# A change to a kernel

A Trainium2 kernel in raw Bass for eight cores. Each change is traced through the code before it is run; then its result is given, and at the end why.

## The inputs

From the reference program:

~~~python
kernel_name = 'mk_xattn_seq_d2_seqx_r8_3f70e7'
~~~

The reference program's inputs, by name, type and shape, before any split over the cores:

~~~text
x: float32 [32, 64, 256]
ctx_1024: float32 [32, 64, 128]
pos_1xS: int32 [1, 64]
mask_BxS_ik0: int32 [32, 64]
L0_xattn_W_mem: float32 [256, 128]
L0_xattn_W_gate: float32 [256, 512]
L0_xattn_b_gate: float32 [256]
L0_xattn_norm_w: float32 [256]
L1_xattn_ln_in_w: float32 [256]
L1_xattn_ln_post_attn_w: float32 [256]
L1_xattn_ln_post_cross_w: float32 [256]
L1_xattn_v_qkv: float32 [256, 768]
L1_xattn_l_qkv: float32 [256, 768]
L1_xattn_v_dense: float32 [256, 256]
L1_xattn_l_dense: float32 [256, 256]
L1_xattn_cq_w: float32 [256, 128]
L1_xattn_ckv_w: float32 [128, 256]
L1_xattn_cdense_w: float32 [128, 256]
L1_xattn_v_gate: float32 [256, 688]
L1_xattn_v_up: float32 [256, 688]
L1_xattn_v_down: float32 [688, 256]
L1_xattn_l_gate: float32 [256, 688]
L1_xattn_l_up: float32 [256, 688]
L1_xattn_l_down: float32 [688, 256]
~~~

## The kernel

This version passes the check below. Parts that the changes do not touch are left out, as marked.

~~~python
from contextlib import ExitStack
import concourse.bass as bass
from concourse import mybir
F32 = mybir.dt.float32
F32R = mybir.dt.float32r
I32 = mybir.dt.int32
ALU = mybir.AluOpType
ACT = mybir.ActivationFunctionType
AX_X = mybir.AxisListType.X
P = 128
B, S, D, C = 32, 64, 256, 128
CORES = 8
TOK = B * S // CORES
NT = TOK // P
KD = D // P
E = 2
HEADS = 16
HD, CHD = D // HEADS, C // HEADS
PAIRS = HEADS // 2
INNER = 688
FULL = INNER // P
LEFT = INNER - FULL * P
UP_LEFT = 64
UNITS = FULL + 1
EPS = 1e-6
MASKED = -1e30
VB, CVB = 2 * HD + 2, 2 * CHD + 2
GU = FULL * 2 * P + UP_LEFT + LEFT
QKV = 3 * D
STAGE = 2 * QKV
RING = 3
HALF = FULL * 2 * D // 2
EPS_COL = D
AT_LN = P + S + 8
AT_TRIG = AT_LN + 3 * KD
AT_POS = AT_TRIG + 2 * HD
AT_MASK = AT_POS + S
FIXED = AT_MASK + 2 * NT
def build_program(nc, a, out):
    with ExitStack() as ctx:
        def sb(name, shape, dt=F32):
            return ctx.enter_context(nc.sbuf_tensor(name, shape, dt))
        def sem(name):
            return ctx.enter_context(nc.semaphore(name))
        def sems(name, n):
            return [sem(f"{name}{k}") for k in range(n)]
# ... lines 47 to 53 left out
        with (nc.sbuf_tensor("xw", [P, KD * C + KD * TOK], F32) as xw,
              nc.sbuf_tensor("cx", [P, TOK + 2 * C], F32) as cx,
              nc.sbuf_tensor("w_l0", [P, KD * D + 2 * D], F32) as w_l0,
              nc.sbuf_tensor("q0", [P, TOK], F32) as q0,
              nc.sbuf_tensor("p0", [P, 2, P], F32) as p0,
              nc.sbuf_tensor("am", [P, TOK], F32) as am,
              nc.sbuf_tensor("xn", [P, NT * D + D], F32) as xn):
            pass
        HB = 3
        hb = sb("hb", [P, HB, TOK])
        h_hi, h_lo = sb("h_hi", [P, UNITS, TOK], F32R), sb("h_lo", [P, UNITS, TOK], F32R)
        up_left = sb("up_left", [LEFT, TOK])
        t_hi, t_lo = sb("t_hi", [P, KD, E, TOK], F32R), sb("t_lo", [P, KD, E, TOK], F32R)
        f = sb("f", [P, NT, D + 1])
        res = sb("res", [P, NT, D + 1])
# ... lines 69 to 71 left out
        kblk = sb("kblk", [P, NT, 2, 2, P])
        vblk = sb("vblk", [P, NT, 2, PAIRS, VB])
        ckblk = sb("ckblk", [P, 4, TOK])
        cvblk = sb("cvblk", [P, NT, 2, PAIRS, CVB])
        ctx_n = sb("ctx_n", [P, NT, D])
        ctx_hi, ctx_lo = sb("ctx_hi", [P, NT, KD, P], F32R), sb("ctx_lo", [P, NT, KD, P], F32R)
# ... lines 78 to 84 left out
        fixed = gxf[:, KD * D:]
        ident, causal, consts = fixed[:, 0:P], fixed[:, P:P + S], fixed[:, P + S:P + S + 8]
        ln = fixed[:, AT_LN:AT_LN + 3 * KD].rearrange("p (n k) -> p n k", n=3)
        trig_tab = fixed[0:S, AT_TRIG:AT_TRIG + 2 * HD]
        pos_i = fixed[0:S, AT_POS:AT_POS + S].bitcast(I32)
        mask_in = fixed[:, AT_MASK:AT_MASK + 2 * NT].bitcast(I32).rearrange("p (n t) -> p n t", n=2)
# ... lines 91 to 94 left out
        pos_f, pos_neg = sb("pos_f", [S, S]), sb("pos_neg", [S, S])
        onehot = sb("onehot", [S, 2, S])
        trig, trig_s = sb("trig", [P, 2, HD]), sb("trig_s", [P, NT, 2, HD])
        top0, sum0 = sb("top0", [P, NT]), sb("sum0", [P, 2, NT])
        top = sb("top", [P, NT, 2, 8])
        inv = sb("inv", [P, NT, PAIRS, 2])
        mean_sq, rms = sb("mean_sq", [P, 4, NT]), sb("rms", [P, 4, NT])
        both, minus_half = sb("both", [P, NT]), sb("minus_half", [P, 1])
        idle = sb("idle", [P, 2 * P], F32R)
        ps = ctx.enter_context(nc.psum_tensor("ps", [P, 8, 512], F32))
        w_mem, x_t = xw[:, 0:KD * C], xw[:, KD * C:].rearrange("p (k n) -> p k n", k=KD)
        c_t, c_tok = cx[:, 0:TOK], cx[:, TOK:].rearrange("p (b c) -> p b c", b=2)
        w_gate_m = w_l0[:, 0:KD * D]
        w_gate_x = gxf[:, 0:KD * D]
        w_ctx = w_l0[:, KD * D:]
        x_tok, norm0 = xn[:, 0:NT * D].rearrange("p (t d) -> p t d", t=NT), xn[:, NT * D:]
        at_cq, at_cdense = 2 * C, 2 * C + KD * C
        w_ckv, w_cq = w_late[:, 0:2 * C], w_late[:, at_cq:at_cdense]
        w_cdense, ln_mlp = w_late[:, at_cdense:at_cdense + D], w_late[:, at_cdense + D:]
        def SC(t, c):
            return 4 * t + c
        def G(t):
            return 4 * t + 2
        def H(t):
            return 4 * t + 3
        def unit_bank(n):
            return SC(n // 2 % NT, n % 2)
        SC0, P0T, GM_CK, TRIG_CV, Q0 = SC(0, 0), SC(0, 1), SC(1, 0), SC(1, 1), H(1)
        def tile(t):
            return slice(t * P, (t + 1) * P)
        def inner(n):
            return slice(0, P if n < FULL else LEFT)
        chunks = [(a["w_qkv"][k], P, E * QKV, qkv_hi[:, k].rearrange("p e n -> p (e n)"),
                   qkv_lo[:, k].rearrange("p e n -> p (e n)")) for k in range(KD)]
        chunks += [(a["w_dense"], P, KD * E * D, dense_hi[:, :, :].rearrange("p k n -> p (k n)"),
                    dense_lo[:, :, :].rearrange("p k n -> p (k n)"))]
        chunks += [(a["w_gu"][k, e], P, GU, gu_hi[:, k, e], gu_lo[:, k, e])
                   for k in range(KD) for e in range(E)]
        FLAT = FULL * E * D
        dh, dl = (w[:, 0:FULL].rearrange("p n c -> p (n c)") for w in (down_hi, down_lo))
# ... lines 135 to 137 left out
        DENSE_CHUNK, GU_CHUNKS = KD, KD + 1 + KD * E
        def lo_splits(n):
            return len([m for m in range(KD, n + 1) if m % RING == n % RING])
# ... lines 141 to 143 left out
        stored = sem("stored")
        w_hi_r, w_lo_r = sems("w_hi_r", len(chunks)), sems("w_lo_r", RING)
        qkv_hi_v, qkv_lo_r = sem("qkv_hi_v"), sem("qkv_lo_r")
        zeroed, filled, scale_r, cq_w_r = sem("zeroed"), sem("filled"), sem("scale_r"), sem("cq_w_r")
        pos_done, trig_mm, trig_r, gm_mm, gm_r = (sem(n) for n in "pos_done trig_mm trig_r gm_mm gm_r".split())
        mask_set, is1, pick_v, picks, half_r, diag_r = (
            sem(n) for n in "mask_set is1 pick_v picks half_r diag_r".split())
        ck_mm, ck_r, cv_r = sem("ck_mm"), sem("ck_r"), sem("cv_r")
        idle_set = sem("idle_set")
        q0_mm, q0_r, sc0_mm, top0_r, low0_r, exp0_r, sum0_r, inv0_r, p0_r = (
# ... lines 154 to 159 left out
        trigs_r, rope_parts, q_rope, k_rope, qt_mm, kt_mm, qt_r, kb_r = (
            sem(n) for n in "trigs_r rope_parts q_rope k_rope qt_mm kt_mm qt_r kb_r".split())
        strip_mm = sems("strip_mm", 2)
        s_mm, top_r, low_r, exp_r, pt_mm, pt_r = (sems(n, 2) for n in "s_mm top_r low_r exp_r pt_mm pt_r".split())
        pv_mm, inv_r, ctx_r = sems("pv_mm", 2), sems("inv_r", 2), sems("ctx_r", 2)
        ctxt_mm, ctx_hi_r, ctx_lo_r, dense_mm, x2_v, x2_r = (
            sem(n) for n in "ctxt_mm ctx_hi_r ctx_lo_r dense_mm x2_v x2_r".split())
# ... lines 167 to 172 left out
        def f32(ap):
            return ap.bitcast(F32)
        block = ctx.enter_context(nc.Block())
        @block.sync
        def _(sp):
            def load_chunk(n):
                src, rows, cols = chunks[n][:3]
                if n >= RING:
                    if n - RING < KD:
                        sp.wait_ge(qkv_lo_r, E * (n - RING + 1))
                    else:
                        sp.wait_ge(w_lo_r[n % RING], lo_splits(n - RING))
                sp.dma_start(stage[0:rows, n % RING, 0:cols], src).then_inc(raw_in[n % RING], 16)
            sp.dma_start(xw[:, :], a["xw"]).then_inc(xw_in, 16)
            sp.dma_start(cx[:, :], a["cx"]).then_inc(cx_in, 16)
            sp.dma_start(gxf[:, :], a["gxf"]).then_inc(gxf_in, 16)
            sp.dma_start(w_l0[:, 0:KD * D + D], a["w_gate_m"]).then_inc(gate_m_in, 16)
            sp.dma_start(b_row[:, :], a["b_gate"]).then_inc(b_in, 16)
            load_chunk(0)
# ... lines 192 to 201 left out
        def _(act):
            def copy(out_, in_, scale=1.0):
                return act.activation(out_, in_, ACT.Copy, scale=scale)
            def split_expert(n, e):
                act.wait_ge(raw_in[n % RING], 16 * (n // RING + 1))
                copy(qkv_hi[:, n, e, :], stage[:, n % RING, e * QKV:(e + 1) * QKV]).then_inc(w_hi_r[n], 1)
            def split_chunk(n):
                _, rows, cols, hi, _ = chunks[n]
                act.wait_ge(raw_in[n % RING], 16 * (n // RING + 1))
                copy(hi, stage[0:rows, n % RING, 0:cols]).then_inc(w_hi_r[n], 1)
            def squares(n, t):
                return (sm[:, t, 0, :], sm[:, t, 1, :], kblk[:, t].rearrange("p m e n -> p (m e n)"),
                        vblk[:, t].rearrange("p b h c -> p (b h c)"))[n]
            def mean_square(n, t, x, width):
                act.activation(squares(n, t)[:, 0:width], x[:, t, 0:width],
                               ACT.Square, scale=float(D) ** -0.5,
                               accum_out=mean_sq[:, n, t:t + 1]).then_inc(sq_r[n], 1)
            def ck_blocks():
                for m in range(4):
                    last = copy(ckblk[:, m, :], ps[:, GM_CK, 0:TOK], consts[:, 2 + m:3 + m])
                last.then_inc(ck_r, 1)
            def cv_blocks():
                cv = ps[:, TRIG_CV, 0:TOK].rearrange("p (t h e c) -> p t h e c", t=NT, h=PAIRS, e=2)
                for b in range(2):
                    for e in range(2):
                        last = copy(cvblk[64 * e:64 * e + 64, :, b, :, e * CHD:(e + 1) * CHD],
                                    cv[64 * b:64 * b + 64, :, :, e, :])
                last.then_inc(cv_r, 1)
            def gate(t):
                act.wait_ge(mcz_mm, t + 1)
                act.activation(f[:, t, 0:D], ps[:, G(t), D:2 * D], ACT.Tanh, scale=0.5).then_inc(tanh_r, 1)
            def squares_f(t):
                act.wait_ge(fused, t + 1)
                mean_square(0, t, f, D + 1)
            def squares_g(t):
                act.wait_ge(g_r, t + 1)
                mean_square(1, t, res, D)
            def split_ft(t):
                act.wait_ge(ft_mm, t + 1)
                for k in range(KD):
                    copy(t_hi[:, k, :, tile(t)], ps[:, H(t), k * E * P:(k + 1) * E * P].rearrange("p (e n) -> p e n", e=E),
                         qkv_scale[:, k:k + 1]).then_inc(ft_hi, 1)
            def trig_scale(t):
                act.wait_ge(rms_r[1], t + 1)
                copy(trig_s[:, t], trig[:, :, :], rms[:, 1, t:t + 1]).then_inc(trigs_r, 1)
            def residual(t):
                act.wait_ge(rms_r[0], t + 1)
                copy(res[:, t, 0:D], res[:, t, 0:D], rms[:, 0, t:t + 1]).then_inc(x1_r, 1)
            def values_out(t):
                act.wait_ge(v_mm, t + 1)
                act.wait_ge(rms_r[1], t + 1)
                copy(v_tok[:, t, :], ps[:, H(t), 0:D], rms[:, 1, t:t + 1]).then_inc(v_r, 1)
            def fill_vblk(t):
                act.wait_ge(v_r, t + 1)
                v = v_tok[:, t, :].rearrange("p (h e c) -> p h e c", h=PAIRS, e=2)
                for b in range(2):
                    for e in range(2):
                        last = copy(vblk[64 * e:64 * e + 64, t, b, :, e * HD:(e + 1) * HD], v[64 * b:64 * b + 64, :, e, :])
                last.then_inc(vb_r, 1)
            def q_out(t):
                act.wait_ge(qt_mm, t + 1)
                copy(q_t[:, t, :, :], ps[:, G(t), 0:2 * P]).then_inc(qt_r, 1)
            def probs(t, k, c):
                act.wait_ge(low_r[k], 2 * t + c + 1)
                if k == 1:
                    act.wait_ge(rms_r[2], t + 1)
                x = sm[:, t, c, :]
                act.activation(x, x, ACT.Exp, scale=float(HD) ** -0.5 if k == 0 else rms[:, 2, t:t + 1]
                               ).then_inc(exp_r[k], 1)
            def probs_t_out(t, k, c):
                act.wait_ge(pt_mm[k], 2 * t + c + 1)
                copy(sm[:, t, c, :], ps[:, SC(t, c), :]).then_inc(pt_r[k], 1)
            def ctx_t_out(t):
                act.wait_ge(ctxt_mm, t + 1)
                copy(ctx_hi[:, t], ps[:, G(t), 0:D].rearrange("p (k n) -> p k n", k=KD)).then_inc(ctx_hi_r, 1)
            def squares_x2(t):
                act.wait_ge(x2_r, t + 1)
                mean_square(2, t, res, D + 1)
            def x2_t_out(t):
                act.wait_ge(x2t_mm, t + 1)
                copy(x2_t[:, t], ps[:, G(t), 0:D]).then_inc(x2t_r, 1)
            def cq_out(t):
                act.wait_ge(cq_mm, t + 1)
                copy(cq_t[:, t, :], ps[:, G(t), 2 * P:3 * P], float(CHD) ** -0.5).then_inc(cq_r, 1)
            def cctx_t_out(t):
                act.wait_ge(cctxt_mm, t + 1)
                copy(cctx_t[:, t, :], ps[:, G(t), 3 * P:4 * P]).then_inc(cctxt_r, 1)
            def squares_x3(t):
                act.wait_ge(cd_mm, t + 1)
                act.activation(squares(3, t)[:, 0:D + 1], ps[:, H(t), 0:D + 1], ACT.Square, scale=float(D) ** -0.5,
                               accum_out=mean_sq[:, 3, t:t + 1]).then_inc(sq_r[3], 1)
            def mi_high(t):
                act.wait_ge(mi_r, t + 1)
                act.wait_ge(rms_r[3], t + 1)
                copy(mi_hi[:, t, :], f[:, t, 0:D], rms[:, 3, t:t + 1]).then_inc(mi_hi_r, 1)
            def mi_high_out(t):
                act.wait_ge(mit_hi_mm, t + 1)
                copy(t_hi[:, :, :, tile(t)], ps[:, G(t), :].rearrange("p (k e n) -> p k e n", k=KD, e=E)
                     ).then_inc(mit_hi_r, 1)
            def tanh_unit(n):
                act.wait_ge(gu_mm, n + 1)
                if n >= HB:
                    act.wait_ge(h_lo_r, n + 1 - HB)
                r = inner(n)
                if n == FULL:
                    copy(up_left[:, :], ps[UP_LEFT:UP_LEFT + LEFT, unit_bank(n), 0:TOK])
                act.activation(hb[r, n % HB, :], ps[r, unit_bank(n), 0:TOK], ACT.Tanh, scale=0.5).then_inc(th_r, 1)
            def split_h(n):
                act.wait_ge(h_r, n + 1)
                r = inner(n)
                copy(h_hi[r, n, :], hb[r, n % HB, :]).then_inc(h_hi_r, 1)
            act.preload_act_table(ACT.Exp)
            act.wait_ge(q0_mm, 1)
            copy(q0[:, :], ps[:, Q0, 0:TOK], float(D) ** -0.5).then_inc(q0_r, 1)
            act.wait_ge(low0_r, 1)
            act.activation(p0[:, 0, :], p0[:, 0, :], ACT.Exp).then_inc(exp0_r, 1)
            act.wait_ge(gm_mm, 1)
            copy(w_ctx[:, D:2 * D], ps[:, GM_CK, 0:D]).then_inc(gm_r, 1)
            act.wait_ge(p0t_mm, 1)
            copy(p0[:, 1, :], ps[:, P0T, 0:P]).then_inc(p0t_r, 1)
            for t in range(NT):
                act.wait_ge(am_mm, t + 1)
                copy(am[:, tile(t)], ps[:, H(t), 0:P]).then_inc(am_r, 1)
            split_expert(0, 1)
            split_expert(1, 0)
            gate(0)
            split_expert(1, 1)
            act.wait_ge(scale_r, 1)
            split_ft(0)
            gate(1)
            act.wait_ge(trig_mm, 1)
            copy(trig[:, :, :], ps[:, TRIG_CV, 0:2 * HD]).then_inc(trig_r, 1)
            squares_f(0)
            squares_g(0)
            split_ft(1)
            squares_f(1)
            squares_g(1)
            copy(ident_r[:, :], ident)
            copy(causal_r[:, :], causal).then_inc(mask_set, 1)
            split_chunk(2)
            trig_scale(0)
            values_out(0)
            fill_vblk(0)
            q_out(0)
            act.wait_ge(ck_mm, 1)
            ck_blocks()
            act.wait_ge(filled, 1)
            cv_blocks()
            trig_scale(1)
            values_out(1)
            split_chunk(3)
            fill_vblk(1)
            residual(0)
            residual(1)
            q_out(1)
            split_chunk(4)
            probs(0, 0, 0)
            split_chunk(5)
            probs(0, 0, 1)
            probs_t_out(0, 0, 0)
            probs(1, 0, 0)
            probs_t_out(0, 0, 1)
            probs(1, 0, 1)
            probs_t_out(1, 0, 0)
            probs_t_out(1, 0, 1)
            split_chunk(6)
            ctx_t_out(0)
            ctx_t_out(1)
            split_chunk(7)
            squares_x2(0)
            split_chunk(8)
            x2_t_out(0)
            squares_x2(1)
            cq_out(0)
            x2_t_out(1)
            cq_out(1)
            probs(0, 1, 0)
            split_chunk(9)
            probs(0, 1, 1)
            probs_t_out(0, 1, 0)
            probs(1, 1, 0)
# ... lines 383 to 393 left out
            mi_high_out(1)
            for n in range(UNITS + 1):
                if n < UNITS:
                    tanh_unit(n)
                if n > 0:
                    split_h(n - 1)
        @block.vector
        def _(dve):
            def split_hi(n, e):
                dve.wait_ge(raw_in[n % RING], 16 * (n // RING + 1))
                dve.tensor_copy(qkv_hi[:, n, e, :], stage[:, n % RING, e * QKV:(e + 1) * QKV]).then_inc(qkv_hi_v, 1)
            def split_lo(n, e):
                if n == 0 and e == 0:
                    dve.wait_ge(qkv_hi_v, 1)
                else:
                    dve.wait_ge(w_hi_r[n], 1 if n == 0 else e + 1)
                dve.tensor_tensor(qkv_lo[:, n, e, :], stage[:, n % RING, e * QKV:(e + 1) * QKV], f32(qkv_hi[:, n, e, :]),
                                  ALU.subtract).then_inc(qkv_lo_r, 1)
            def lo_part(out_, full, hi_part):
                return dve.tensor_tensor(out_, full, f32(hi_part), ALU.subtract)
            def weighted_sum(out_, in0, factor, in1):
                return dve.scalar_tensor_tensor(out=out_, in0=in0, scalar=factor, in1=in1, op0=ALU.mult, op1=ALU.add)
            def positions():
                dve.wait_ge(gxf_in, 16)
                dve.tensor_copy(pos_f[:, :], pos_i).then_inc(pos_done, 1)
                dve.wait_ge(pos_done, 1)
                dve.tensor_scalar(pos_neg[:, :], pos_f[:, :], 0.0, float(S), ALU.is_lt, ALU.mult).then_inc(pos_done, 1)
                dve.wait_ge(pos_done, 2)
                dve.tensor_tensor(pos_f[:, :], pos_f[:, :], pos_neg[:, :], ALU.add).then_inc(pos_done, 1)
                dve.wait_ge(pos_done, 3)
                dve.tensor_scalar(pos_f[:, :], pos_f[:, :], 0.0, float(S - 1), ALU.max, ALU.min).then_inc(pos_done, 1)
                dve.wait_ge(pos_done, 4)
                dve.tensor_scalar(onehot[:, :, :], pos_f[:, :].unsqueeze(1).to_broadcast([S, 2, S]),
                                  consts[0:S, 7:8], None, ALU.is_equal).then_inc(pos_done, 1)
            def picking():
                dve.wait_ge(gxf_in, 16)
                dve.tensor_scalar(mask_is1[:, :, :], mask_in, 1.0, None, ALU.is_equal).then_inc(is1, 1)
                dve.wait_ge(is1, 1)
                dve.scalar_tensor_tensor(out=pick[:, 0, :], in0=mask_is1[:, 0, :], scalar=consts[:, 6:7],
                                         in1=mask_is1[:, 1, :], op0=ALU.mult, op1=ALU.mult).then_inc(pick_v, 1)
                dve.wait_ge(pick_v, 1)
                dve.tensor_scalar(pick[:, 1, :], pick[:, 0, :], -1.0, 1.0, ALU.mult, ALU.add).then_inc(picks, 1)
                dve.wait_ge(picks, 1)
                dve.tensor_scalar(pick_half[:, :, :], pick[:, :, :], 0.5, None, ALU.mult).then_inc(half_r, 1)
            def softmax0():
                sc0 = ps[:, SC0, 0:P].rearrange("p (t s) -> p t s", s=S)
                p = p0[:, 0, :].rearrange("p (t s) -> p t s", s=S)
                dve.wait_ge(sc0_mm, 1)
# ... lines 442 to 450 left out
                dve.tensor_tensor(p, p, sum0[:, 1, :].unsqueeze(2).to_broadcast([P, NT, S]), ALU.mult).then_inc(p0_r, 1)
            def fuse(t):
                x = f[:, t, 0:D]
                dve.wait_ge(tanh_r, t + 1)
                dve.scalar_tensor_tensor(out=x, in0=x, scalar=1.0, in1=ps[:, G(t), 0:D],
                                         op0=ALU.add, op1=ALU.mult).then_inc(gated, 1)
                dve.wait_ge(gated, t + 1)
                dve.wait_ge(xn_in, 16)
                weighted_sum(x, x, 0.5, x_tok[:, t, :]).then_inc(fused, 1)
            def weigh(t):
                dve.wait_ge(fused, t + 1)
                dve.wait_ge(xn_in, 16)
                dve.tensor_tensor(res[:, t, 0:D], f[:, t, 0:D], norm0, ALU.mult).then_inc(g_r, 1)
            def split_ft(t):
                dve.wait_ge(ft_hi, KD * (t + 1))
                for k in range(KD):
                    dve.scalar_tensor_tensor(
                        out=t_lo[:, k, :, tile(t)], in0=ps[:, H(t), k * E * P:(k + 1) * E * P].rearrange("p (e n) -> p e n", e=E),
                        scalar=qkv_scale[:, k:k + 1], in1=f32(t_hi[:, k, :, tile(t)]), op0=ALU.mult, op1=ALU.subtract
                    ).then_inc(ft_lo, 1)
            def rotary(t, part):
                dve.wait_ge(trigs_r, t + 1)
                dve.wait_ge(qk_mm, t + 1)
                cols = slice(part * D, (part + 1) * D)
                ra, rb, qk = sm[:, t, 0, cols], ps[:, SC(t, part), 0:D], ps[:, G(t), cols]
                dve.tensor_tensor(ra.rearrange("p (h c) -> p h c", c=HD), qk.rearrange("p (h c) -> p h c", c=HD),
                                  trig_s[:, t, 0, :].unsqueeze(1).to_broadcast([P, HEADS, HD]), ALU.mult)
                q, r = (x.rearrange("p (h e c) -> p h e c", h=HEADS, e=2) for x in (qk, rb))
                for e in range(2):
                    sin = trig_s[:, t, 1, e * HD // 2:(e + 1) * HD // 2]
                    last = dve.tensor_tensor(r[:, :, e, :], q[:, :, 1 - e, :],
                                             sin.unsqueeze(1).to_broadcast([P, HEADS, HD // 2]), ALU.mult)
                last.then_inc(rope_parts, 1)
                dve.wait_ge(rope_parts, 2 * t + (1 if part else 2))
                dve.tensor_tensor(ra, ra, rb, ALU.add).then_inc(k_rope if part else q_rope, 1)
            def k_out(t):
                dve.wait_ge(kt_mm, t + 1)
                k = ps[:, H(t), D:2 * D].rearrange("p (m n) -> p m n", m=2)
                dve.tensor_tensor(kblk[:, t], k.unsqueeze(2).to_broadcast([P, 2, 2, P]),
                                  consts[:, 0:2].unsqueeze(1).unsqueeze(3).to_broadcast([P, 2, 2, P]), ALU.mult).then_inc(kb_r, 1)
            def less_top(t, k, c):
                src = ps[:, SC(t, c), :].rearrange("p (g s) -> p g s", s=S)
                to = sm[:, t, c, :].rearrange("p (g s) -> p g s", s=S)
                highest = top[:, t, c, :]
                dve.wait_ge(s_mm[k], 2 * t + c + 1)
                dve.tensor_reduce(highest, src, AX_X, ALU.max).then_inc(top_r[k], 1)
                dve.wait_ge(top_r[k], 2 * t + c + 1)
                dve.tensor_tensor(to, src, highest.unsqueeze(2).to_broadcast([P, 8, S]),
                                  ALU.subtract).then_inc(low_r[k], 1)
            def context(t, k):
                width, block_, to = ((HD, VB, ctx_n), (CHD, CVB, cctx_n))[k]
                dve.wait_ge(pv_mm[k], t + 1)
                pv = ps[:, H(t), 0:PAIRS * block_].rearrange("p (h c) -> p h c", c=block_)
                dve.reciprocal(inv[:, t, :, :], pv[:, :, 2 * width:block_]).then_inc(inv_r[k], 1)
                dve.wait_ge(inv_r[k], t + 1)
                to = to[:, t, :].rearrange("p (h e c) -> p h e c", h=PAIRS, e=2)
                for e in range(2):
                    last = dve.tensor_tensor(to[:, :, e, :], pv[:, :, e * width:(e + 1) * width],
                                             inv[:, t, :, e:e + 1].to_broadcast([P, PAIRS, width]), ALU.mult)
                last.then_inc(ctx_r[k], 1)
            def ctx_t_low(t):
                dve.wait_ge(ctx_hi_r, t + 1)
                lo_part(ctx_lo[:, t], ps[:, G(t), 0:D].rearrange("p (k n) -> p k n", k=KD), ctx_hi[:, t]).then_inc(ctx_lo_r, 1)
            def add_dense(t):
                dve.wait_ge(x1_r, t + 1)
                dve.wait_ge(dense_mm, t + 1)
                dve.wait_ge(picks, 1)
                weighted_sum(res[:, t, 0:D], ps[:, H(t), 0:D], pick[:, 0, t:t + 1], res[:, t, 0:D]).then_inc(x2_v, 1)
                dve.wait_ge(x2_v, t + 1)
                weighted_sum(res[:, t, 0:D], ps[:, H(t), D:2 * D], pick[:, 1, t:t + 1], res[:, t, 0:D]).then_inc(x2_r, 1)
            def x3_weigh(t):
                dve.wait_ge(sq_r[3], t + 1)
                dve.wait_ge(late_in, 16)
                dve.tensor_tensor(f[:, t, 0:D], ps[:, H(t), 0:D], ln_mlp, ALU.mult).then_inc(mi_r, 1)
            def x3_out(t):
                dve.wait_ge(sq_r[3], t + 1)
                dve.tensor_copy(res[:, t, 0:D], ps[:, H(t), 0:D]).then_inc(x3_r, 1)
            def mi_low(t):
                dve.wait_ge(mi_hi_r, t + 1)
                dve.scalar_tensor_tensor(out=mi_lo[:, t, :], in0=f[:, t, 0:D], scalar=rms[:, 3, t:t + 1],
                                         in1=f32(mi_hi[:, t, :]), op0=ALU.mult, op1=ALU.subtract).then_inc(mi_lo_r, 1)
            def mi_low_out(t):
                dve.wait_ge(mit_lo_mm, t + 1)
                dve.tensor_copy(t_lo[:, :, :, tile(t)], ps[:, H(t), :].rearrange("p (k e n) -> p k e n", k=KD, e=E)
                                ).then_inc(mit_lo_r, 1)
            def mlp(n):
                r = inner(n)
                bank, h = ps[r, unit_bank(n), :], hb[r, n % HB, :]
                dve.wait_ge(th_r, n + 1)
                dve.scalar_tensor_tensor(out=h, in0=h, scalar=1.0, in1=bank[:, 0:TOK],
                                         op0=ALU.add, op1=ALU.mult).then_inc(tg_r, 1)
                dve.wait_ge(tg_r, n + 1)
                up = bank[:, TOK:2 * TOK] if n < FULL else up_left[:, :]
                dve.tensor_tensor(h, h, up, ALU.mult).then_inc(h_r, 1)
            def result(t):
                dve.wait_ge(half_r, 1)
                dve.wait_ge(down_mm, t + 1)
                weighted_sum(res[:, t, 0:D], ps[:, H(t), 0:D], pick_half[:, 0, t:t + 1], res[:, t, 0:D]).then_inc(y_v, 1)
                dve.wait_ge(y_v, t + 1)
                second = ps[:, H(t), D:2 * D]
                if t == NT - 1:
                    second = ps[:, G(t), 0:D]
                    dve.wait_ge(down_mm, t + 2)
                weighted_sum(y[:, t, :], second, pick_half[:, 1, t:t + 1], res[:, t, 0:D]).then_inc(y_r, 1)
# ... lines 555 to 557 left out
            dve.memset(ones_row[:, :], 1.0).then_inc(zeroed, 1)
            dve.wait_ge(zeroed, 2)
            for e in range(2):
                dve.memset(vblk[64 * e:64 * e + 64, :, :, :, 2 * HD + e:2 * HD + e + 1], 1.0)
                last = dve.memset(cvblk[64 * e:64 * e + 64, :, :, :, 2 * CHD + e:2 * CHD + e + 1], 1.0)
            last.then_inc(filled, 1)
            softmax0()
            picking()
            split_hi(0, 0)
            split_lo(0, 0)
            split_lo(0, 1)
            fuse(0)
            split_lo(1, 0)
            fuse(1)
            positions()
            split_ft(0)
            weigh(0)
            split_lo(1, 1)
            weigh(1)
            split_ft(1)
            rotary(0, 1)
            rotary(0, 0)
            k_out(0)
            rotary(1, 1)
            rotary(1, 0)
            k_out(1)
            less_top(0, 0, 0)
            less_top(0, 0, 1)
            less_top(1, 0, 0)
            less_top(1, 0, 1)
# ... lines 588 to 612 left out
        def _(pool):
            def split_lo(n):
                _, rows, cols, hi, lo = chunks[n]
                pool.wait_ge(w_hi_r[n], 1)
                pool.tensor_tensor(lo, stage[0:rows, n % RING, 0:cols], f32(hi), ALU.subtract
                                   ).then_inc(w_lo_r[n % RING], 1)
            def root(n, t):
                pool.wait_ge(sq_r[n], t + 1)
                pool.tensor_tensor(rms[:, n, t:t + 1], mean_sq[:, n, t:t + 1], minus_half[:, :], ALU.pow
                                   ).then_inc(rms_r[n], 1)
            def root_both(t):
                pool.wait_ge(sq_r[0], t + 1)
                pool.wait_ge(sq_r[1], t + 1)
                pool.tensor_scalar(both[:, t:t + 1], mean_sq[:, 0, t:t + 1], EPS, mean_sq[:, 1, t:t + 1],
                                   ALU.mult, ALU.add).then_inc(vsum_r, 1)
                pool.wait_ge(vsum_r, t + 1)
                pool.tensor_tensor(rms[:, 1, t:t + 1], both[:, t:t + 1], minus_half[:, :], ALU.pow
                                   ).then_inc(rms_r[1], 1)
            def h_low(n):
                r = inner(n)
                pool.wait_ge(h_hi_r, n + 1)
                pool.tensor_tensor(h_lo[r, n, :], hb[r, n % HB, :], f32(h_hi[r, n, :]), ALU.subtract).then_inc(h_lo_r, 1)
            def cross_q_weights():
                pool.wait_ge(late_in, 16)
                for k in range(KD):
                    last = pool.tensor_tensor(w_cq[:, k * C:(k + 1) * C], w_cq[:, k * C:(k + 1) * C],
                                              ln[:, 1, k:k + 1].to_broadcast([P, C]), ALU.mult)
                last.then_inc(cq_w_r, 1)
# ... lines 641 to 654 left out
            cross_q_weights()
            split_lo(2)
            split_lo(3)
            split_lo(4)
            split_lo(5)
            split_lo(6)
            split_lo(7)
            split_lo(8)
            root(2, 0)
            split_lo(9)
            root(2, 1)
            root(3, 0)
# ... lines 667 to 670 left out
        def _(pe):
            def mm(o, lhs, rhs, start=True, stop=True):
                return pe.matmul(o, lhs, rhs, start=start, stop=stop, skip_group_check=True)
            def product(o, lh, ll, rh, rl, start=False, stop=False):
                mm(o, lh, rh, start, False)
                mm(o, lh, rl, False, False)
                return mm(o, ll, rh, False, stop)
            def keep_warm(n, bank):
                for _ in range(n):
                    mm(ps[:, bank, 0:2 * P], idle[:, 0:P], idle[:, :])
            def gate_bias(t):
                pe.wait_ge(zeroed, 2)
                pe.wait_ge(b_in, 16)
                mm(ps[:, G(t), D:2 * D], ones_row[:, :], b_row[:, :], False, False)
            def gate_x(t, k):
                z = ps[:, G(t), D:2 * D]
                mm(z, x_t[:, k, tile(t)], w_gate_x[:, k * D:(k + 1) * D], k == 0, False)
            def scores0():
                pe.wait_ge(q0_r, 1)
                pe.wait_ge(cx_in, 16)
                for t in range(NT):
                    for b in range(2):
                        c = slice(t * P + b * S, t * P + (b + 1) * S)
                        last = mm(ps[64 * b:64 * b + 64, SC0, t * S:(t + 1) * S], q0[:, c], c_t[:, c])
                last.then_inc(sc0_mm, 1)
            def probs0_t():
                pe.wait_ge(p0_r, 1)
                pe.transpose(ps[:, P0T, 0:P], p0[:, 0, :], ident).then_inc(p0t_mm, 1)
            def attend0():
                pe.wait_ge(p0t_r, 1)
                for t in range(NT):
                    r = slice(64 * t, 64 * t + 64)
                    for b in range(2):
                        last = mm(ps[:, H(t), b * S:(b + 1) * S], c_tok[r, b, :], p0[r, 1, b * S:(b + 1) * S])
                    last.then_inc(am_mm, 1)
            def context_gate(t):
                pe.wait_ge(gm_r, 1)
                pe.wait_ge(am_r, t + 1)
                mm(ps[:, G(t), :], am[:, tile(t)], w_ctx, False, True).then_inc(mcz_mm, 1)
            def ctx_kv():
                pe.wait_ge(late_in, 16)
                pe.wait_ge(gm_r, 1)
                pe.wait_ge(trig_r, 1)
                mm(ps[:, GM_CK, 0:TOK], w_ckv[:, 0:C], c_t)
                for t in range(NT):
                    last = mm(ps[:, TRIG_CV, t * P:(t + 1) * P], c_t[:, tile(t)], w_ckv[:, C:2 * C])
                last.then_inc(ck_mm, 1)
            def fused_t(t):
                pe.wait_ge(fused, t + 1)
                pe.wait_ge(diag_r, t + 1)
                for k in range(KD):
                    last = mm(ps[:, H(t), k * E * P:(k + 1) * E * P], f[:, t, k * P:(k + 1) * P], f32(diag[:, t]))
                last.then_inc(ft_mm, 1)
            def qkv_high(t, k):
                pe.wait_ge(ft_hi, KD * t + k + 1)
                for e in range(E):
                    pe.wait_ge(qkv_lo_r, E * k + e + 1)
                    mm(ps[:, G(t), :], t_hi[:, k, e, tile(t)], qkv_hi[:, k, e, 0:2 * D], k + e == 0, False)
                    mm(ps[:, G(t), :], t_hi[:, k, e, tile(t)], qkv_lo[:, k, e, 0:2 * D], False, False)
            def qkv_low(t):
                for k in range(KD):
                    pe.wait_ge(ft_lo, KD * t + k + 1)
                    for e in range(E):
                        last = mm(ps[:, G(t), :], t_lo[:, k, e, tile(t)], qkv_hi[:, k, e, 0:2 * D], False, k + e == KD + E - 2)
                last.then_inc(qk_mm, 1)
            def qkv_values(t):
                pe.wait_ge(ft_lo, KD * (t + 1))
                w = slice(2 * D, 3 * D)
                for k in range(KD):
                    for e in range(E):
                        last = product(ps[:, H(t), 0:D], t_hi[:, k, e, tile(t)], t_lo[:, k, e, tile(t)], qkv_hi[:, k, e, w],
                                       qkv_lo[:, k, e, w], k + e == 0, k + e == KD + E - 2)
                last.then_inc(v_mm, 1)
            def mask(t, idle_products=0):
                if t == 0:
                    pe.wait_ge(mask_set, 1)
                    pe.wait_ge(am_r, 1)
                else:
                    pe.wait_ge(ck_r, 1)
                    pe.wait_ge(cv_r, 1)
                keep_warm(idle_products, SC(t, 0))
                for c in range(2):
                    mm(ps[:, SC(t, c), :], ident_r[:, :], causal_r[:, :].unsqueeze(1).to_broadcast([P, 8, S]), True, False)
            def keys_t(t, idle_products=0):
                pe.wait_ge(v_r, t + 1)
                keep_warm(idle_products, H(t))
                pe.wait_ge(k_rope, t + 1)
                for i in range(2, 4):
                    last = pe.transpose(ps[:, H(t), i * P:(i + 1) * P], sm[:, t, 0, i * P:(i + 1) * P], ident)
                last.then_inc(kt_mm, 1)
            def queries_t(t):
                pe.wait_ge(q_rope, t + 1)
                for i in range(2):
                    last = pe.transpose(ps[:, G(t), i * P:(i + 1) * P], sm[:, t, 0, i * P:(i + 1) * P], ident)
                last.then_inc(qt_mm, 1)
            def scores(t):
                pe.wait_ge(qt_r, t + 1)
                pe.wait_ge(kb_r, t + 1)
                for j in range(4):
                    if j >= 2:
                        pe.wait_ge(strip_mm[0], 2 * t + j - 1)
                    for m in range(2):
                        for b in range(2):
                            r, s = slice(32 * j, 32 * j + 32), slice(b * S, (b + 1) * S)
                            at = j // 2 * 2 * P + m * P
                            last = mm(ps[64 * b:64 * b + 64, SC(t, j % 2), at:at + P], q_t[r, t, m, s],
                                      kblk[r, t, m, :, s], False, True)
                    last.then_inc((strip_mm, s_mm)[j // 2][0], 1)
            def cross_scores(t):
                pe.wait_ge(cq_r, t + 1)
                pe.wait_ge(ck_r, 1)
                for j in range(4):
                    if j >= 2:
                        pe.wait_ge(strip_mm[1], 2 * t + j - 1)
                    for b in range(2):
                        r, s = slice(32 * j, 32 * j + 32), slice(b * S, (b + 1) * S)
                        last = mm(ps[64 * b:64 * b + 64, SC(t, j % 2), j // 2 * 2 * P:(j // 2 + 1) * 2 * P], cq_t[r, t, s],
                                  ckblk[r, :, t * P + b * S:t * P + (b + 1) * S])
                    last.then_inc((strip_mm, s_mm)[j // 2][1], 1)
            def probs_t(t, k, c):
                pe.wait_ge(exp_r[k], 2 * t + c + 1)
                for i in range(4):
                    last = pe.transpose(ps[:, SC(t, c), i * P:(i + 1) * P], sm[:, t, c, i * P:(i + 1) * P], ident)
                last.then_inc(pt_mm[k], 1)
            def values(t, k, c):
                pe.wait_ge(pt_r[k], 2 * t + c + 1)
                if k == 0 and c == 0:
                    pe.wait_ge(filled, 1)
                    pe.wait_ge(vb_r, t + 1)
                blocks, width = ((vblk, VB), (cvblk, CVB))[k]
                for h in range(PAIRS):
                    j, m = (h % 4, h // 4) if k == 0 else (h // 2, h % 2)
                    if j % 2 != c:
                        continue
                    at = j // 2 * 2 * P + m * P
                    for b in range(2):
                        last = mm(ps[64 * b:64 * b + 64, H(t), h * width:(h + 1) * width],
                                  sm[:, t, j % 2, at + b * S:at + (b + 1) * S], blocks[:, t, b, h, :])
                if c == 1:
                    last.then_inc(pv_mm[k], 1)
            def context_t(t):
                pe.wait_ge(ctx_r[0], t + 1)
                for k in range(KD):
                    last = pe.transpose(ps[:, G(t), k * P:(k + 1) * P], ctx_n[:, t, k * P:(k + 1) * P], ident)
                last.then_inc(ctxt_mm, 1)
            def dense(t):
                pe.wait_ge(w_lo_r[DENSE_CHUNK % RING], lo_splits(DENSE_CHUNK))
                pe.wait_ge(ctx_hi_r, t + 1)
                for k in range(KD):
                    mm(ps[:, H(t), :], ctx_hi[:, t, k, :], dense_hi[:, k, :], k == 0, False)
                    mm(ps[:, H(t), :], ctx_hi[:, t, k, :], dense_lo[:, k, :], False, False)
                pe.wait_ge(ctx_lo_r, t + 1)
                for k in range(KD):
                    last = mm(ps[:, H(t), :], ctx_lo[:, t, k, :], dense_hi[:, k, :], False, k == KD - 1)
                last.then_inc(dense_mm, 1)
            def cross_input_t(t):
                pe.wait_ge(x2_r, t + 1)
                for k in range(KD):
                    last = pe.transpose(ps[:, G(t), k * P:(k + 1) * P], res[:, t, k * P:(k + 1) * P], ident)
                last.then_inc(x2t_mm, 1)
            def cross_q(t):
                pe.wait_ge(x2t_r, t + 1)
                pe.wait_ge(cq_w_r, 1)
                for k in range(KD):
                    last = mm(ps[:, G(t), 2 * P:3 * P], w_cq[:, k * C:(k + 1) * C], x2_t[:, t, k, :], k == 0, k == KD - 1)
                last.then_inc(cq_mm, 1)
            def cross_context_t(t):
                pe.wait_ge(ctx_r[1], t + 1)
                pe.transpose(ps[:, G(t), 3 * P:4 * P], cctx_n[:, t, :], ident).then_inc(cctxt_mm, 1)
            def cross_residual(t):
                pe.wait_ge(ctx_r[1], t + 1)
                pe.wait_ge(x2_r, t + 1)
                mm(ps[:, H(t), 0:D + 1], ident, res[:, t, :], True, False)
            def cross_dense(t):
                pe.wait_ge(cctxt_r, t + 1)
                mm(ps[:, H(t), 0:D], cctx_t[:, t, :], w_cdense, False, True).then_inc(cd_mm, 1)
            def mlp_input_t(t):
                pe.wait_ge(mi_hi_r, t + 1)
                for k in range(KD):
                    last = mm(ps[:, G(t), k * E * P:(k + 1) * E * P], mi_hi[:, t, k * P:(k + 1) * P], diag[:, t])
                last.then_inc(mit_hi_mm, 1)
                pe.wait_ge(mi_lo_r, t + 1)
                pe.wait_ge(x3_r, t + 1)
                for k in range(KD):
                    last = mm(ps[:, H(t), k * E * P:(k + 1) * E * P], mi_lo[:, t, k * P:(k + 1) * P], diag[:, t])
                last.then_inc(mit_lo_mm, 1)
            def gate_up(n):
# ... lines 858 to 863 left out
                for low in range(2):
                    if low and n == 0:
                        pe.wait_ge(mit_lo_r, NT)
                    for u in range(2 if n < FULL else 1):
                        width = P if n < FULL else UP_LEFT + LEFT
                        w = slice(n * 2 * P + u * P, n * 2 * P + u * P + width)
                        o = ps[0:width, unit_bank(n), u * TOK:(u + 1) * TOK]
                        for k in range(KD):
                            for e in range(E):
                                if low:
                                    last = mm(o, gu_hi[:, k, e, w], t_lo[:, k, e, :], False, k + e == KD + E - 2)
                                else:
                                    mm(o, gu_hi[:, k, e, w], t_hi[:, k, e, :], u + k + e == 0, False)
                                    mm(o, gu_lo[:, k, e, w], t_hi[:, k, e, :], False, False)
                last.then_inc(gu_mm, 1)
            def down(t):
                parts = [(H(t), slice(0, E * D))] if t < NT - 1 else [(H(t), slice(0, D)), (G(t), slice(D, E * D))]
                for bank, cols in parts:
                    for n in range(UNITS):
# ... lines 883 to 887 left out
                        r = inner(n)
                        last = product(ps[:, bank, 0:cols.stop - cols.start], h_hi[r, n, tile(t)], h_lo[r, n, tile(t)],
                                       down_hi[r, n, cols], down_lo[r, n, cols], n == 0, n == UNITS - 1)
                    last.then_inc(down_mm, 1)
            pe.wait_ge(idle_set, 1)
            keep_warm(12, H(0))
            pe.wait_ge(xw_in, 16)
            for k in range(KD):
                last = mm(ps[:, Q0, 0:TOK], w_mem[:, k * C:(k + 1) * C], x_t[:, k, :], k == 0, k == KD - 1)
            last.then_inc(q0_mm, 1)
            keep_warm(4, H(0))
            scores0()
            keep_warm(6, H(0))
            pe.wait_ge(gxf_in, 16)
            gate_x(0, 0)
            gate_x(0, 1)
            pe.wait_ge(gate_m_in, 16)
            for k in range(KD):
                last = mm(ps[:, GM_CK, 0:D], w_mem[:, k * C:(k + 1) * C], w_gate_m[:, k * D:(k + 1) * D],
                          k == 0, k == KD - 1)
            last.then_inc(gm_mm, 1)
            probs0_t()
            gate_bias(0)
            attend0()
            gate_x(1, 0)
            context_gate(0)
            gate_x(1, 1)
            gate_bias(1)
            context_gate(1)
            keep_warm(3, SC0)
            fused_t(0)
            qkv_high(0, 0)
            fused_t(1)
            pe.wait_ge(pos_done, 5)
            mm(ps[:, TRIG_CV, 0:2 * HD], onehot[:, :, :], trig_tab).then_inc(trig_mm, 1)
            qkv_high(0, 1)
            qkv_values(0)
            qkv_low(0)
            ctx_kv()
            qkv_high(1, 0)
            qkv_values(1)
            keys_t(0)
            qkv_high(1, 1)
            queries_t(0)
            qkv_low(1)
            mask(0)
            scores(0)
            keys_t(1)
            queries_t(1)
            mask(1)
            keep_warm(5, G(0))
            scores(1)
            probs_t(0, 0, 0)
            keep_warm(9, G(0))
            probs_t(0, 0, 1)
            values(0, 0, 0)
            probs_t(1, 0, 0)
            values(0, 0, 1)
            probs_t(1, 0, 1)
            values(1, 0, 0)
            context_t(0)
            values(1, 0, 1)
            dense(0)
            context_t(1)
            dense(1)
            cross_input_t(0)
            cross_q(0)
            cross_input_t(1)
            keep_warm(4, H(0))
            cross_scores(0)
            cross_q(1)
            keep_warm(5, H(1))
            cross_scores(1)
# ... lines 961 to 973 left out
            cross_residual(0)
            keep_warm(1, SC(0, 0))
            cross_dense(0)
            cross_context_t(1)
            cross_residual(1)
            keep_warm(1, SC(1, 0))
            cross_dense(1)
            keep_warm(8, G(0))
            mlp_input_t(0)
            mlp_input_t(1)
            keep_warm(5, SC(0, 0))
            for n in range(UNITS):
                gate_up(n)
            for t in range(NT):
                down(t)
def kernel(**inputs):
# ... lines 990 to 993 left out
    def by_k(w):
        return w.reshape(-1, P, w.shape[1]).transpose(1, 0, 2).reshape(P, -1)
    x, cx = v["x"].reshape(CORES, TOK, D), v["ctx_1024"].reshape(CORES, TOK, C)
    x_t = x.transpose(0, 2, 1).reshape(CORES, KD, P, TOK).transpose(0, 2, 1, 3).reshape(CORES, P, KD * TOK)
    w_mem = np.broadcast_to(by_k(v["L0_xattn_W_mem"]), (CORES, P, KD * C))
    ctx_tok = cx.reshape(CORES, NT, 2, S, C).transpose(0, 1, 3, 2, 4).reshape(CORES, P, 2 * C)
    types = v["mask_BxS_ik0"].reshape(-1)
    split = {
        "xw": np.concatenate([w_mem, x_t], axis=2),
        "cx": np.concatenate([cx.transpose(0, 2, 1), ctx_tok], axis=2),
        "xn": np.concatenate([x.reshape(CORES, NT, P, D).transpose(0, 2, 1, 3).reshape(CORES, P, NT * D),
# ... lines 1005 to 1008 left out
    w_gate_m = np.concatenate([by_k(wg[D:]), v["L0_xattn_W_mem"].T], axis=1)
# ... lines 1010 to 1050 left out
    a = {n: nc.dram_tensor(f"in_{n}", x.shape, mybir.dt.from_np(x.dtype), kind="ExternalInput").ap()
         for n, x in {**shared, **per_core[0]}.items()}
    out = nc.dram_tensor("out_y", (NT, P, D), F32, kind="ExternalOutput").ap()
# ... lines 1054 to 1058 left out
~~~

## The check

Each version is built for the chip and then run in the instruction-level simulator with its race detector on. The run must end, and the outputs must be finite and agree with the reference within bounds. A version can fail by a data race, a semaphore race, a deadlock, NaN or inf, wrong values, a read of memory that it has not written, or a refusal by the build. The simulator fills memory that was never written with NaN and refuses most reads of bytes that still belong to an earlier tile.

## Change 1, to the kernel above

~~~diff
--- before.py
+++ after.py
@@ -119,7 +119,8 @@
             return 4 * t + 3
         def unit_bank(n):
             return SC(n // 2 % NT, n % 2)
-        SC0, P0T, GM_CK, TRIG_CV, Q0 = SC(0, 0), SC(0, 1), SC(1, 0), SC(1, 1), H(1)
+        SC0, P0T, GM, TRIG, Q0 = SC(0, 0), SC(0, 1), SC(1, 0), SC(1, 1), H(1)
+        CK, CV = SC(0, 0), SC(0, 1)
         def tile(t):
             return slice(t * P, (t + 1) * P)
         def inner(n):
@@ -218,10 +219,10 @@
                                accum_out=mean_sq[:, n, t:t + 1]).then_inc(sq_r[n], 1)
             def ck_blocks():
                 for m in range(4):
-                    last = copy(ckblk[:, m, :], ps[:, GM_CK, 0:TOK], consts[:, 2 + m:3 + m])
+                    last = copy(ckblk[:, m, :], ps[:, CK, 0:TOK], consts[:, 2 + m:3 + m])
                 last.then_inc(ck_r, 1)
             def cv_blocks():
-                cv = ps[:, TRIG_CV, 0:TOK].rearrange("p (t h e c) -> p t h e c", t=NT, h=PAIRS, e=2)
+                cv = ps[:, CV, 0:TOK].rearrange("p (t h e c) -> p t h e c", t=NT, h=PAIRS, e=2)
                 for b in range(2):
                     for e in range(2):
                         last = copy(cvblk[64 * e:64 * e + 64, :, b, :, e * CHD:(e + 1) * CHD],
@@ -316,26 +317,25 @@
             act.wait_ge(low0_r, 1)
             act.activation(p0[:, 0, :], p0[:, 0, :], ACT.Exp).then_inc(exp0_r, 1)
             act.wait_ge(gm_mm, 1)
-            copy(w_ctx[:, D:2 * D], ps[:, GM_CK, 0:D]).then_inc(gm_r, 1)
+            copy(w_ctx[:, D:2 * D], ps[:, GM, 0:D]).then_inc(gm_r, 1)
             act.wait_ge(p0t_mm, 1)
             copy(p0[:, 1, :], ps[:, P0T, 0:P]).then_inc(p0t_r, 1)
             for t in range(NT):
                 act.wait_ge(am_mm, t + 1)
                 copy(am[:, tile(t)], ps[:, H(t), 0:P]).then_inc(am_r, 1)
             split_expert(0, 1)
+            gate(0)
+            gate(1)
             split_expert(1, 0)
-            gate(0)
-            split_expert(1, 1)
             act.wait_ge(scale_r, 1)
             split_ft(0)
-            gate(1)
-            act.wait_ge(trig_mm, 1)
-            copy(trig[:, :, :], ps[:, TRIG_CV, 0:2 * HD]).then_inc(trig_r, 1)
+            split_ft(1)
             squares_f(0)
             squares_g(0)
-            split_ft(1)
             squares_f(1)
             squares_g(1)
+            act.wait_ge(trig_mm, 1)
+            copy(trig[:, :, :], ps[:, TRIG, 0:2 * HD]).then_inc(trig_r, 1)
             copy(ident_r[:, :], ident)
             copy(causal_r[:, :], causal).then_inc(mask_set, 1)
             split_chunk(2)
@@ -343,10 +343,6 @@
             values_out(0)
             fill_vblk(0)
             q_out(0)
-            act.wait_ge(ck_mm, 1)
-            ck_blocks()
-            act.wait_ge(filled, 1)
-            cv_blocks()
             trig_scale(1)
             values_out(1)
             split_chunk(3)
@@ -366,7 +362,11 @@
             probs_t_out(1, 0, 1)
             split_chunk(6)
             ctx_t_out(0)
+            act.wait_ge(ck_mm, 1)
+            ck_blocks()
             ctx_t_out(1)
+            act.wait_ge(filled, 1)
+            cv_blocks()
             split_chunk(7)
             squares_x2(0)
             split_chunk(8)
@@ -403,10 +403,10 @@
                 dve.wait_ge(raw_in[n % RING], 16 * (n // RING + 1))
                 dve.tensor_copy(qkv_hi[:, n, e, :], stage[:, n % RING, e * QKV:(e + 1) * QKV]).then_inc(qkv_hi_v, 1)
             def split_lo(n, e):
-                if n == 0 and e == 0:
-                    dve.wait_ge(qkv_hi_v, 1)
+                if e == n:
+                    dve.wait_ge(qkv_hi_v, n + 1)
                 else:
-                    dve.wait_ge(w_hi_r[n], 1 if n == 0 else e + 1)
+                    dve.wait_ge(w_hi_r[n], 1)
                 dve.tensor_tensor(qkv_lo[:, n, e, :], stage[:, n % RING, e * QKV:(e + 1) * QKV], f32(qkv_hi[:, n, e, :]),
                                   ALU.subtract).then_inc(qkv_lo_r, 1)
             def lo_part(out_, full, hi_part):
@@ -567,12 +567,13 @@
             split_lo(0, 0)
             split_lo(0, 1)
             fuse(0)
+            fuse(1)
+            split_hi(1, 1)
             split_lo(1, 0)
-            fuse(1)
+            split_lo(1, 1)
+            weigh(0)
+            split_ft(0)
             positions()
-            split_ft(0)
-            weigh(0)
-            split_lo(1, 1)
             weigh(1)
             split_ft(1)
             rotary(0, 1)
@@ -709,11 +710,10 @@
                 mm(ps[:, G(t), :], am[:, tile(t)], w_ctx, False, True).then_inc(mcz_mm, 1)
             def ctx_kv():
                 pe.wait_ge(late_in, 16)
-                pe.wait_ge(gm_r, 1)
-                pe.wait_ge(trig_r, 1)
-                mm(ps[:, GM_CK, 0:TOK], w_ckv[:, 0:C], c_t)
+                pe.wait_ge(pv_mm[0], 1)
+                mm(ps[:, CK, 0:TOK], w_ckv[:, 0:C], c_t)
                 for t in range(NT):
-                    last = mm(ps[:, TRIG_CV, t * P:(t + 1) * P], c_t[:, tile(t)], w_ckv[:, C:2 * C])
+                    last = mm(ps[:, CV, t * P:(t + 1) * P], c_t[:, tile(t)], w_ckv[:, C:2 * C])
                 last.then_inc(ck_mm, 1)
             def fused_t(t):
                 pe.wait_ge(fused, t + 1)
@@ -745,9 +745,6 @@
                 if t == 0:
                     pe.wait_ge(mask_set, 1)
                     pe.wait_ge(am_r, 1)
-                else:
-                    pe.wait_ge(ck_r, 1)
-                    pe.wait_ge(cv_r, 1)
                 keep_warm(idle_products, SC(t, 0))
                 for c in range(2):
                     mm(ps[:, SC(t, c), :], ident_r[:, :], causal_r[:, :].unsqueeze(1).to_broadcast([P, 8, S]), True, False)
@@ -779,6 +776,7 @@
             def cross_scores(t):
                 pe.wait_ge(cq_r, t + 1)
                 pe.wait_ge(ck_r, 1)
+                pe.wait_ge(cv_r, 1)
                 for j in range(4):
                     if j >= 2:
                         pe.wait_ge(strip_mm[1], 2 * t + j - 1)
@@ -903,7 +901,7 @@
             gate_x(0, 1)
             pe.wait_ge(gate_m_in, 16)
             for k in range(KD):
-                last = mm(ps[:, GM_CK, 0:D], w_mem[:, k * C:(k + 1) * C], w_gate_m[:, k * D:(k + 1) * D],
+                last = mm(ps[:, GM, 0:D], w_mem[:, k * C:(k + 1) * C], w_gate_m[:, k * D:(k + 1) * D],
                           k == 0, k == KD - 1)
             last.then_inc(gm_mm, 1)
             probs0_t()
@@ -916,14 +914,13 @@
             context_gate(1)
             keep_warm(3, SC0)
             fused_t(0)
+            fused_t(1)
             qkv_high(0, 0)
-            fused_t(1)
-            pe.wait_ge(pos_done, 5)
-            mm(ps[:, TRIG_CV, 0:2 * HD], onehot[:, :, :], trig_tab).then_inc(trig_mm, 1)
             qkv_high(0, 1)
             qkv_values(0)
+            pe.wait_ge(pos_done, 5)
+            mm(ps[:, TRIG, 0:2 * HD], onehot[:, :, :], trig_tab).then_inc(trig_mm, 1)
             qkv_low(0)
-            ctx_kv()
             qkv_high(1, 0)
             qkv_values(1)
             keys_t(0)
@@ -945,6 +942,7 @@
             values(0, 0, 1)
             probs_t(1, 0, 1)
             values(1, 0, 0)
+            ctx_kv()
             context_t(0)
             values(1, 0, 1)
             dense(0)
~~~

### Trace

1. Hunks in order.
   - Bank names: GM = SC(1,0) = 4, TRIG = SC(1,1) = 5; new CK = SC(0,0) = 0, CV = SC(0,1) = 1.
   - `ck_blocks` and `cv_blocks` read banks 0 and 1.
   - ACT: both `gate` calls come before `split_expert(1, 0)`; `split_expert(1, 1)` is gone; `split_ft(1)` goes before the squares; the `trig` copy goes after all four squares.
   - ACT: `ck_blocks` and `cv_blocks` move around `ctx_t_out(0)` and `ctx_t_out(1)`.
   - DVE: `split_lo` gets new waits, `split_hi(1, 1)` is new, `positions` moves after `split_ft(0)`, `weigh(0)` moves up.
   - PE: `ctx_kv` moves after `values(1, 0, 0)`, loses its waits on `gm_r` and `trig_r`, and gains `pv_mm[0] >= 1`.
   - PE: `mask(1)` loses `ck_r` and `cv_r`; `cross_scores` gains `cv_r`; `fused_t(1)` moves up; the trig product follows `qkv_values(0)`.

2. Weight halves. DVE increments `qkv_hi_v` at split_hi(0,0) to 1 and at split_hi(1,1) to 2. split_lo(0,0) waits 1 and split_lo(1,1) waits `n + 1` = 2. split_lo(0,1) waits `w_hi_r[0] >= 1`, which ACT's split_expert(0,1) gives; split_lo(1,0) waits `w_hi_r[1] >= 1`, from split_expert(1,0). All four halves have a writer. `qkv_lo_r` still rises in the order (0,0), (0,1), (1,0), (1,1), so PE's `E * k + e + 1` fits. split_hi(1,1) waits `raw_in[1] >= 16`. Slot 0 is reloaded at `qkv_lo_r >= 2` and slot 1 at 4, after all readers. This is closed.

3. Can the early order stall? PE: context_gate(1), then fused_t(0) and fused_t(1), which need `fused` = 2 and `diag_r`. DVE fuse(1) needs `tanh_r` = 2, and ACT's gate(1) needs `mcz_mm` = 2, already issued on PE. ACT split_ft(0) needs ft_mm 1. DVE split_ft(0) needs ft_hi 2, then positions runs to pos_done 5. PE reaches the trig product after qkv_values(0), which needs ft_lo 2, incremented before positions. ACT waits `g_r >= 2` in squares_g(1); DVE gives it in weigh(1), after positions. ACT then waits `trig_mm`. No cycle appears.

4. Banks in the early part. fused_t(1) writes H(1) = 7, whose earlier reader is the ACT copy to `am`; `am_r >= 2` was waited in context_gate(1). G(1) is next written by qkv_high(1,0), after `fused >= 2`. DVE's read of H(0) waits for both ACT reads through `ft_hi`. These are ordered.

5. Banks 4 and 5 without the waits in `mask(1)`. GM's read gives `gm_r`, waited on by context_gate before. TRIG's ACT read of bank 5 precedes trig_scale(1) on ACT; DVE's rotary(1,1) scratch write to bank 5 waits `trigs_r >= 2`. ACT's queue is a strict FIFO, and the later increment follows the earlier read. mask(1) comes after keys_t(1) and queries_t(1), which wait k_rope 2 and q_rope 2, so DVE is done with both banks. The lost waits are replaced.

6. The moved ctx_kv. Bank 0 was last read by probs_t_out(0,0,0) and bank 1 by probs_t_out(0,0,1); values(0,0,0) and values(0,0,1) waited `pt_r[0]` 1 and 2. Both banks are free. `ck_mm` comes after all three products, so ACT does not read while PE writes. cross_scores(0) rewrites them only after `ck_r` and `cv_r`. The CV products start in disjoint columns and each is complete alone, so cleared bits lose nothing.

7. Is `c_t` still there so late? The closed group lies under later tensors: xw takes bytes 0 to 3072 and cx 3072 to 5120. hb takes 3 * 256 * 4 = 3072 bytes, exactly xw; h_hi takes 3072 to 9216. h_hi is written only by split_h in the MLP, after cross attention. c_t survives. `cvblk` is read in values(t,1,c), behind cross_scores' `cv_r` on PE.

8. Late stalls. ACT: ctx_t_out(0) needs ctxt_mm 1, which PE issues after ctx_kv; then ck_mm is already coming. PE's cross_scores(0) comes after cq_out on ACT, itself after both block builds. `filled` is an early DVE increment. The load that raises `late_in` is in omitted lines, but it was needed earlier before. No cycle.

9. The trig copy. Writer on ACT: `copy(trig[:, :, :], ps[:, TRIG, 0:2 * HD]).then_inc(trig_r, 1)`. Reader, also ACT: `copy(trig_s[:, t], trig[:, :, :], rms[:, 1, t:t + 1])`, behind `act.wait_ge(rms_r[1], t + 1)`. Does that wait cover the write? Previously the copy preceded squares_f(0) and squares_g(0), whose `sq_r` increments Pool's root_both(0) waits on before raising `rms_r[1]`. So rms_r[1] = 1 implied the trig copy was complete. Now squares_f(0) and squares_g(0) come before the copy, and so do those of t = 1. `rms_r[1]` may be 1, even 2, before the trig product is issued.

10. Is there another wait between them? ACT issues the trig copy, ident_r, causal_r (raises `mask_set`), split_chunk(2) (waits `raw_in[2] >= 16`, a load of slot 2 with no condition since 2 < RING), then trig_scale(0). None depends on the copy's completion. `trig_r` now has no printed waiter: its one wait was in ctx_kv, on PE. Pool's call of root_both is in left-out lines; a hidden wait there on `mask_set` or on `w_hi_r[2]` would cover it, and the printed body shows none.

11. Does one queue suffice? ScalarE starts in order, but under the Trainium skill's "VectorE: DVE Perf Modes" page a same-engine read after write without a semaphore is unsafe, with a ScalarE accumulator case read stale; three other ACT instructions stand between here, so silicon might give good data. A semaphore-based race detector does not count them. The kernel itself waits on its own engine's increments for such reads: `v_r` in fill_vblk, `fused` in weigh, `x2_v` in add_dense. The write of `trig` and the read in trig_scale(0) are therefore unordered.

12. Weighing. Staging, banks 0, 1, 4 and 5, the overlay and the queues all hold. The one fault left is the RAW pair on `trig` between two ACT instructions, its indirect order removed by moving the squares ahead. It stands on every schedule for a detector that follows semaphores. The residual doubt is whether that detector takes ACT's order as completion, or whether hidden Pool lines add a wait. The forecast is a reported data race at trig_scale(0).

Verdict before the run: it fails with a data race (chance of passing: 27 in 100).

### Result

The version failed with a data race.

~~~text
RaceCondition: Single-core race (core 0)
READ(trig) without proper synchronization with prior op WRITE(trig) which is Activation instruction #19, but this READ is only synchronized with Activation instructions through #16.
Prior Instruction I-120 : ACT Activation wait:S[trig_mm]>=1 out=[dt.float32@trig_set:[[32, 128], [1, 32]]] in=[dt.float32@ps_set+2560:[[4096, 128], [1, 32]], 0, 1, 0] func=ActivationFunctionType.Copy  update:S[trig_r]++1
Current Instruction I-126 : ACT Activation wait:S[rms_r1]>=1 out=[dt.float32@trig_s_set:[[64, 128], [1, 32]]] in=[dt.float32@trig_set:[[32, 128], [1, 32]], 0, dt.float32@rms_set+2:[[8, 128], [1, 1]], 0] func=ActivationFunctionType.Copy  update:S[trigs_r]++1
~~~

## Trying a fix

Step 9 of the trace found this fault: the prior write I-120 is the `trig` copy (Activation #19), and the current read I-126 in `trig_scale(0)` waits only `rms_r1`, which covers Activation through #16. The repair must wait `trig_r >= 1` before that read; `trig_scale` keeps the moved squares.

~~~diff
--- before.py
+++ after.py
@@ -244,4 +244,5 @@
                          qkv_scale[:, k:k + 1]).then_inc(ft_hi, 1)
             def trig_scale(t):
+                act.wait_ge(trig_r, 1)
                 act.wait_ge(rms_r[1], t + 1)
                 copy(trig_s[:, t], trig[:, :, :], rms[:, 1, t:t + 1]).then_inc(trigs_r, 1)
~~~

The copy raises `trig_r` to 1 on completion, earlier in the same queue, so the wait orders the read and cannot deadlock on its own. Through `trigs_r` it also orders the copy's read of bank 5 before DVE's scratch write and, by `k_rope`, before `mask(1)`. The patch adds no count or space. The remaining risk is a fault that the first hid, in the moved `ctx_kv` or the late `c_t` read; the printed waits appear to cover both. Chance of passing: 88 in 100.

The patched version passed the check.

The run confirms that `trig_r >= 1` closes the race and that no second fault shows in the moved lines, though it was not run on a chip. The patch cures the fault and keeps the whole change. It gives up only the overlap of the copy's completion with the start of `trig_scale(0)`. At t = 1 the wait is already met. One wait just before the call `trig_scale(0)` is another place to mend.

## Why change 1 failed

The rule, from the message, is that queue order on ACT does not count as completion. Before the change the `trig` copy stood ahead of `squares_f(0)` and `squares_g(0)`, so the `rms_r[1]` wait covered it.

The skill page on VectorE calls an adjacent same-engine read after write unsafe and reports a stale ScalarE case. Here three activations intervene, and for DVE one intervening op removed staleness. The chip result for ACT is unclear.

The trace in hindsight. The forecast was right, and by the real cause. Steps 9 and 11 decided it: step 9 on the lost cover of `rms_r[1]`, step 11 on queue order being no completion.

Step 10 left open whether hidden Pool lines wait on `mask_set` or `w_hi_r[2]`. The message's "through #16" settles that they give no cover. Step 12's doubt, whether the detector takes ACT's order as completion, is settled too: it does not. The trace named no second fault, and the patched version keeps the moved `ctx_kv` and the bank reuse, which the check accepts.

To carry over. When a write moves later on its own queue, past the instructions whose increments lead to a reader's wait, recount which instruction that wait now covers, even if writer and reader share an engine. A semaphore left with no waiter, such as `trig_r` here, is a place to look.
